# A change to a kernel

A Trainium2 kernel in raw Bass. Each change is traced through the code before it is run; then its result is given, and at the end why.

## The inputs

The reference program's inputs, by name, type and shape:

~~~text
x: float32 [3125, 256]
src: int32 [50000]
dst: int32 [50000]
edge_attr_16: float32 [50000, 16]
edge_type_3: int32 [50000]
node_type_6: int32 [3125]
L0_gnn_Wk: float32 [6, 256, 256]
L0_gnn_bk: float32 [6, 256]
L0_gnn_Wq: float32 [6, 256, 256]
L0_gnn_bq: float32 [6, 256]
L0_gnn_Wv: float32 [6, 256, 256]
L0_gnn_bv: float32 [6, 256]
L0_gnn_relation_pri: float32 [3, 8]
L0_gnn_Wa: float32 [3, 32, 32]
L0_gnn_Wm: float32 [3, 32, 32]
L0_gnn_ln_g: float32 [256]
L0_gnn_ln_b: float32 [256]
L0_mix_Wqkv: float32 [768, 256]
L0_mix_ln1_g: float32 [256]
L0_mix_ln1_b: float32 [256]
L0_mix_W1: float32 [256, 256]
L0_mix_b1: float32 [256]
L0_mix_W2: float32 [256, 256]
L0_mix_b2: float32 [256]
L0_mix_ln2_g: float32 [256]
L0_mix_ln2_b: float32 [256]
L0_ffn_attention_mask: float32 [8, 1, 1, 128]
L0_ffn_wr: float32 [256, 1]
L0_ffn_br: float32 [1]
L0_ffn_w1: float32 [256, 1024]
L0_ffn_b1: float32 [1024]
L0_ffn_w2: float32 [1024, 256]
L0_ffn_b2: float32 [256]
~~~

## The kernel

This version passes the check below. Parts that the changes do not touch are left out, as marked.

~~~python
from contextlib import ExitStack
import numpy as np
import concourse.bass as bass
import concourse.mybir as mybir
F32 = mybir.dt.float32
I32 = mybir.dt.int32
BF16 = mybir.dt.bfloat16
ALU = mybir.AluOpType
ACT = mybir.ActivationFunctionType
AX = mybir.AxisListType.X
ds = bass.ds
P = 128
# ... lines 13 to 15 left out
NTY, ETY = 6, 3
TH = ETY * H
# ... lines 18 to 22 left out
EG = 4
BT = 2 * EG
NB = -(-E // (P * BT))
ET = NB * BT
NG = ET // EG
NHG = 2 * NG
RING = 7
RING_BIG = RING - 1
QRING = 4
KRING = 2
WN = 21
KW = WN * ETY
NPASS = -(-N // (2 * WN))
ERAW = -(-ET // P)
UN, CG = 6, 3
MIX_PARTS = [(t, min(2, NT - t)) for t in range(0, NT, 2)]
HP = P // 2
SEARCH_AT = 6
SEARCH_STEPS = 4 + NT + 4
SELECT_STEPS = 1 + C + 1 + 4
NU = -(-NG // UN)
# ... lines 44 to 69 left out
def build(nc, a, out):
    def scratch(name, shape, dt=F32):
        return nc.dram_tensor(name, shape, dt, kind="Internal").ap()
    kv_d = scratch("kv_scratch", (NP + NS * P, 2 * D))
    q_d = scratch("q_scratch", (NP + NS * P, ETY * D))
    xn_d = scratch("xn_scratch", (NP, D))
# ... lines 76 to 82 stand in the diff
        def sb(name, shape, dt=F32):
            return ctx.enter_context(nc.sbuf_tensor(name, shape, dt))
        class Arena:
            def __init__(self, name, size):
# ... lines 87 to 89 left out
            def take(self, *shape):
                n = int(np.prod(shape))
                v = self.t[:, self.at:self.at + n]
                self.at += n
                assert self.at <= self.size, self.at
                if len(shape) == 2:
                    return v.rearrange("p (a b) -> p a b", b=shape[1])
                if len(shape) == 3:
                    return v.rearrange("p (a b c) -> p a b c", b=shape[1], c=shape[2])
                if len(shape) == 4:
                    return v.rearrange("p (a b c d) -> p a b c d", b=shape[1], c=shape[2], d=shape[3])
                return v
        ident = sb("ident", [P, P])
        identb = sb("identb", [P, P], BF16)
# ... lines 104 to 116 left out
        bd_m = sb("bd_m", [P, ETY, P])
        iota_n = sb("iota_n", [P, 1])
        nhalf = sb("nhalf", [P, NT])
        kvd = sb("kvd", [P, C, 132])
        src_i = sb("src_i", [P, ET], I32)
        dstf = sb("dstf", [P, ET])
        typf = sb("typf", [P, ET], BF16)
        keyb = sb("keyb", [P, ET], BF16)
        mask3 = sb("mask3", [P, ET, ETY], BF16)
        valid = sb("valid", [P, ET], BF16)
# ... lines 127 to 137 left out
        big = Arena("big", NG * C * 2 * KW + RING_BIG * EG * 2 * D)
        edge = Arena("edge", 7808)
# ... lines 140 to 145 left out
        bd_a = big.take(C, ETY, HP)
        wkvT = big.take(C, 2 * D)
        mix_at = big.at
        raw = big.take(3 * ERAW * P).bitcast(I32).rearrange("p (a b c) -> p a b c", b=ERAW, c=P)
        rawf = big.take(3, ERAW * P)
        rel = big.take(ET)
        inw = big.take(ET)
        base0 = big.take(NHG)
        next0 = big.take(NHG)
        past = big.take(ET)
        rel_end = big.at
        iota_pi = big.take(1).bitcast(I32)
        iota_p = big.take(1)
        lanes_i = big.take(P).bitcast(I32)
        lanes = big.take(P)
        hmask = big.take(132)
        tri = big.take(P)
        key_rows = big.take(ERAW, P // 2).rearrange("p a b -> p (a b)").bitcast(BF16).rearrange("p (b c) -> p b c", c=P)
        slot_i = big.take(NS).bitcast(I32)
        slot_j = big.take(NS)
        typ_i = big.take(P).bitcast(I32)
        typ_t = big.take(P)
        is_ty = big.take(NTY, NT)
        before_ty = big.take(NTY, NT)
        total_ty = big.take(NTY, NT)
# ... lines 171 to 223 left out
        tab_q = edge.take(2, ETY * D)
        xr = edge.take(2, D)
        edge.reset()
        big.reset()
        ustore = big.take(NG, C, 2 * KW)
# ... lines 229 to 235 stand in the diff
        qwin = edge.take(QRING, D)
        s3 = edge.take(2, (BT + 1) * TH)
        ex = edge.take(2, BT * TH)
        mx = edge.take(2, P)
        ysum = edge.take(D)
        neg_key = edge.take(ET)
# ... lines 242 to 245 left out
        fb_s = big.take(ET, H)
        fb_s3 = big.take(ET, TH)
        fb_qi = big.take(ET).bitcast(I32)
        fb_idx = big.take(BT).bitcast(I32)
        fb_idq = big.take(BT).bitcast(I32)
        big.reset(kv_at + 2 * EG * 2 * D)
        fb_q = big.take(BT, D)
        fb_f = big.take(ET)
        fb_in = big.take(ET)
        big.reset(kv_at + 4 * EG * 2 * D)
        fb_w = big.take(ET, H)
# ... lines 257 to 262 left out
        fb_v = big.take(BT, D)
        fb_oh = big.take(BT, KW + 1)
        rows_c = edge.take(NT, D)
        selT = edge.take(C, ETY, P)
# ... lines 267 to 281 left out
        stg = [big.take(C, ETY, UN * RW) for _ in range(2)]
        keep = big.take(2, UN // CG, D)
        fsp = big.take(C, ETY, NG)
        FSP_FREE = max(g for g in range(NG) if g % RING == (big.at - 1 - kv_at) // (EG * 2 * D)) + 1
# ... lines 286 to 309 left out
        psum = ctx.enter_context(nc.psum_tensor("ps", [P, 8 * 512], F32))
        ps = [psum[:, i * 512:(i + 1) * 512] for i in range(8)]
# ... lines 312 to 325 left out
        def settle(eng):
            eng.sem_inc(settled[0], 1)
# ... lines 328 to 360 left out
        def at_least(eng, event, count):
            if count > 0:
                eng.wait_ge(event, count)
        def halves(v):
            return v.rearrange("p (g k) -> p g k", k=2)
        def window_marks(c, dve, dist_t, in_t):
            c(dve.scalar_tensor_tensor(in_t, dist_t, 0.0, valid[:, :], ALU.is_ge, ALU.mult))
            c(dve.scalar_tensor_tensor(in_t, dist_t, float(WN), in_t, ALU.is_lt, ALU.mult))
            c(dve.scalar_tensor_tensor(dist_t, dist_t, float(ETY), typf[:, :], ALU.mult, ALU.add))
            c(dve.scalar_tensor_tensor(dist_t, dist_t, 1.0, in_t, ALU.add, ALU.mult))
            c(dve.tensor_scalar(keyb[:, :], dist_t, -1.0, None, ALU.add))
        def type_marks(c, dve, in_t, tmp):
            for t in range(ETY):
# ... lines 374 to 384 left out
        s_xnst, s_padst = sem("xn_stored"), sem("padding_stored")
# ... lines 386 to 393 left out
        s_keys = sem("keys_by_rows")
# ... lines 395 to 412 left out
        with nc.Block() as block:
            @block.sync
            def _(sp):
# ... lines 416 to 428 left out
                full, per = (ERAW - 1) * P * P, ERAW - 1
                rest = (E - full) // P
                tail = E - full - rest * P
                for j, name in enumerate(("src", "dst", "edge_type_3")):
                    flat_d = a[name]
                    sp.dma_start(raw[:, j, 0:per, :], flat_d[0:full].rearrange("(b r c) -> r b c", r=P, c=P)
                                 ).then_inc(s_edges, 16)
                    sp.dma_start(raw[0:rest, j, per, :], flat_d[full:full + rest * P].rearrange("(r c) -> r c", c=P)
                                 ).then_inc(s_edges, 16)
                    sp.dma_start(raw[rest:rest + 1, j, per, 0:tail],
                                 flat_d[full + rest * P:E].rearrange("(r c) -> r c", r=1)).then_inc(s_edges, 16)
                sp.dma_start(wqT[:, :, :], qkv[:, :, 0:D]).then_inc(s_wq, 16)
                for n, name in enumerate(("L0_gnn_Wk", "L0_gnn_Wv", "L0_gnn_Wq")):
# ... lines 442 to 444 left out
                for n, name in enumerate(("L0_gnn_bk", "L0_gnn_bv")):
                    for y in range(NTY):
                        sp.dma_start(kv_bias[:, y, n * D:(n + 1) * D], a[name][y:y + 1, :].to_broadcast([P, D])
                                     ).then_inc(s_bias, 16)
                sp.dma_start(pri[:, :], a["L0_gnn_relation_pri"].rearrange("(r t) h -> r (t h)", r=1).to_broadcast([P, TH])
                             ).then_inc(s_bias, 16)
                for name in mix_vecs:
                    sp.dma_start(vecs[name][:, :], a[name].rearrange("(r d) -> r d", r=1).to_broadcast([P, D])
# ... lines 453 to 458 left out
                                 a["L0_gnn_Wm"].rearrange("t d k -> d t k")).then_inc(s_bd, 16)
                sp.dma_start(b1c[:, :], a["mix_b1_cols"]).then_inc(s_vec, 16)
                sp.dma_start(ln1g[:, :], a["mix_ln1_g_cols"]).then_inc(s_vec, 16)
                sp.dma_start(ln1b[:, :], a["mix_ln1_b_cols"]).then_inc(s_vec, 16)
# ... lines 463 to 471 stand in the diff
                def load_x(t):
                    if t is None:
                        return
                    seen(sp, m_out, t.at(-2))
                    n = P if t.t < NT - 1 else LAST
                    sp.dma_start(xr[0:n, t.k, :], x_d[t.t * P:t.t * P + n, :]).then_inc(m_xin[t.k], 16)
                def keep_mix(t):
# ... lines 479 to 481 left out
                    if t.t == 2:
                        for name in late_vecs:
                            sp.dma_start(vecs[name][:, :], a[name].rearrange("(r d) -> r d", r=1).to_broadcast([P, D])
                                         ).then_inc(s_late, 16)
                        sp.dma_start(wr[:, :], a["L0_ffn_wr"].rearrange("(r d) o -> r (d o)", r=1).to_broadcast([P, D])
                                     ).then_inc(s_late, 16)
                        sp.dma_start(br[:, :], a["L0_ffn_br"].rearrange("(r d) -> r d", r=1).to_broadcast([P, 1])
                                     ).then_inc(s_late, 16)
                        sp.dma_start(fb1[:, :], a["ffn_b1_cols"]).then_inc(s_late, 16)
                load_x(Tile(0, 0, NT))
# ... lines 492 to 498 stand in the diff
            @block.gpsimd
            def _(pool):
                c = Chain(pool, pc)
                pool.memset(raw[:, 0:2, ERAW - 1, :], 0)
                pool.memset(raw[:, 2, ERAW - 1, :], ETY)
# ... lines 504 to 519 left out
                pool.tensor_copy(identb[:, :], ident[:, :])
                pool.tensor_copy(iota_p, iota_pi).then_inc(s_const, 1)
                c(pool.memset(valid[:, :], 1.0))
                c(pool.affine_select(out=valid[:, :], in_=valid[:, :], compare_op=ALU.is_ge, fill=0.0, base=E - 1,
                                     pattern=[[-P, ET]], channel_multiplier=-1))
# ... lines 525 to 531 left out
                pool.sem_inc(s_const2, 1)
# ... lines 533 to 608 left out
            def _(act):
                def normalise(t):
# ... lines 611 to 614 left out
                    act.activation(rows[:, t, :], rows[:, t, :], ACT.Identity, bias=nmr_all[:, t:t + 1],
# ... lines 616 to 627 left out
                for t in range(NT):
                    front(t + 1)
                    act.wait_ge(k_ps, t + 1)
                    at_least(act, exp_done, t - 1)
                    act.activation(kmin[:, t % 2, :], ps[2 + t % 2][:, 0:D], ACT.Relu, scale=-1.0).then_inc(min_done, 1)
                    at_least(act, kf_done, t - 1)
# ... lines 634 to 658 left out
                def q_out(t):
# ... lines 660 to 663 left out
                    for hf in range(2):
                        ins = act.activation(tab_q[:, t.k, :].rearrange("p (t c h n) -> p c t h n", c=C, h=2, n=HP)
                                             [:, :, :, hf, :],
                                             ps[3 + hf][:, 0:C * ETY * HP].rearrange("p (c t n) -> p c t n", c=C, t=ETY),
# ... lines 668 to 676 left out
                def centre(t):
# ... lines 678 to 682 left out
                    act.activation(xh[:, t.k, :], tx[:, t.k, :], ACT.Identity, bias=nmr[:, t.k:t.k + 1],
# ... lines 684 to 693 left out
                def affine(t):
# ... lines 695 to 698 left out
                    for ch in range(C):
                        ins = act.activation(x1T[:, t.t % 3, ch * P:(ch + 1) * P], ps[6][:, ch * P:(ch + 1) * P], ACT.Identity,
                                             bias=ln1b[:, ch:ch + 1], scale=ln1g[:, ch:ch + 1])
                    ins.then_inc(m_x1, 1)
                def gelu(t):
# ... lines 704 to 707 left out
                    for j in range(C):
                        ins = act.activation(hT[:, t.k, j * P:(j + 1) * P], ps[7][:, j * P:(j + 1) * P], ACT.Gelu,
                                             bias=b1c[:, j:j + 1])
# ... lines 711 to 721 left out
            def _(pe):
# ... lines 723 to 729 left out
                def front(t):
# ... lines 731 to 733 left out
                    at_least(pe, cols_done, t - 1)
# ... lines 735 to 746 left out
                def turn_edges(j, turn):
                    pe.wait_ge(s_rawf, 1)
                    at_least(pe, s_edge, turn)
                    for b in range(ERAW):
                        r = min(P, ET - b * P)
# ... lines 752 to 755 left out
                for t in range(NT):
# ... lines 757 to 759 left out
                    at_least(pe, kf_done, t - 1)
# ... lines 761 to 774 left out
                    if t == 15:
                        pe.wait_ge(s_marked, 1)
                        pe.wait_ge(s_tiled, 1)
                        for j in range(NT):
                            n = P if j < NT - 1 else LAST
                            ins = pe.matmul(ps[4][:, 0:2 * NS], lane_of[0:n, j, :], slot_of_node[0:n, j, :],
                                            start=(j == 0), stop=(j == NT - 1))
                        ins.then_inc(s_permT, 1)
                    if t == 18:
# ... lines 784 to 791 stand in the diff
                        pe.wait_ge(s_keys, 3)
                        pe.matmul(ps[7][:, 0:1], ones[:, :], bad[:, 0:1], start=True, stop=True).then_inc(s_badall, 1)
                back(NT - 2)
                back(NT - 1)
                def turn_in(t):
# ... lines 797 to 803 left out
                def by_type(t):
# ... lines 805 to 810 left out
                    for ch in range(C):
                        for hf in range(2):
                            r = slice(hf * HP, (hf + 1) * HP)
                            ins = pe.matmul(ps[3 + hf][:, ch * ETY * HP:(ch + 1) * ETY * HP], qT[r, t.k, ch * P:(ch + 1) * P],
# ... lines 815 to 918 left out
            def _(dve):
# ... lines 920 to 966 left out
                def positions():
                    c(dve.tensor_tensor(before_ty, before_ty, scan[at], ALU.add))
                    c(dve.tensor_tensor(before_ty, before_ty, total_ty, ALU.subtract))
                    c(dve.scalar_tensor_tensor(before_ty,
                                               start_f[:, 0:NTY].rearrange("p (y t) -> p y t", t=1).to_broadcast([P, NTY, NT]),
# ... lines 972 to 979 left out
                    dve.sem_inc(s_pos, 1)
                def mark_tiles():
                    c(dve.tensor_tensor(in_tile, slot_j.rearrange("p (t j) -> p t j", t=1).to_broadcast([P, NT, NS]),
                                        tile_f.rearrange("p (t j) -> p t j", j=1).to_broadcast([P, NT, NS]), ALU.is_equal))
                    dve.tensor_tensor(slot_of_node[:, :, 0:NS], in_tile, lanes[:, 1:NT + 1].rearrange("p (t j) -> p t j", j=1)
                                      .to_broadcast([P, NT, NS]), ALU.mult)
# ... lines 986 to 991 left out
                def bases():
# ... lines 993 to 995 left out
                    dve.sem_inc(s_edge, 1)
                    dve.tensor_copy(base_i[:, :], base0)
                    dve.tensor_scalar(base_q[:, :], base0, float(ETY), None, ALU.mult)
                    dve.tensor_scalar(iota_n[0:64, :], iota_p[0:64, :], -1.0, None, ALU.mult)
                    dve.tensor_scalar(iota_n[64:P, :], iota_p[64:P, :], -1.0, 64.0, ALU.mult, ALU.add)
                def distances():
                    c(dve.tensor_tensor(halves(rel), halves(dstf[:, :]),
                                        base0.rearrange("p (g k) -> p g k", k=1).to_broadcast([P, NHG, 2]), ALU.subtract))
                    c(dve.memset(next0, -BIG))
                    c(dve.tensor_tensor(next0[:, 0:NHG - 1], base0[:, 1:NHG], base0[:, 0:NHG - 1], ALU.subtract))
                def beyond():
                    c(dve.tensor_tensor(halves(past), halves(rel),
                                        next0.rearrange("p (g k) -> p g k", k=1).to_broadcast([P, NHG, 2]), ALU.is_gt))
                    c(dve.tensor_tensor(past, past, valid[:, :], ALU.mult))
                def outside():
# ... lines 1011 to 1015 left out
                    dve.sem_inc(s_bad, 1)
                def slots():
# ... lines 1018 to 1026 left out
                    dve.sem_inc(s_perm, 1)
                def scaled_blocks():
# ... lines 1029 to 1034 left out
                    for ch in (1, 0):
                        for hf in range(2):
                            r = slice(hf * HP, (hf + 1) * HP)
                            h = 4 * ch + 2 * hf
                            c(dve.tensor_tensor(bd_a[r, ch, :, :].rearrange("p t (h d) -> p t h d", d=DK),
                                                bd_a[r, 0, :, :].rearrange("p t (h d) -> p t h d", d=DK),
                                                pri[r, :].rearrange("p (t h d) -> p t h d", t=ETY, d=1)
                                                [:, :, h:h + 2, :].to_broadcast([HP, ETY, 2, DK]), ALU.mult))
                    dve.sem_inc(s_pri, 1)
# ... lines 1044 to 1046 left out
                for t in range(NT):
                    at_least(dve, acc_done, t - 1)
# ... lines 1049 to 1067 left out
                    if t == 7:
                        dve.wait_ge(s_eT, 1)
                        dve.tensor_copy(dstf[:, :], ps[7][:, 0:ET]).then_inc(s_edge, 1)
# ... lines 1071 to 1075 left out
                    if t == 11:
                        dve.wait_ge(s_eT, 2)
                        dve.tensor_copy(typf[:, :], ps[7][:, 0:ET]).then_inc(s_edge, 1)
                        dve.wait_ge(s_edge, 3)
                    if t == 12:
                        beyond()
                    if t == 13:
                        dve.wait_ge(s_eT, 3)
                        dve.tensor_copy(src_i[:, :], ps[7][:, 0:ET]).then_inc(s_edge, 1)
                    if t == 14:
                        window_marks(c, dve, rel, inw)
                        dve.sem_inc(s_keys, 1)
                    if t == 16:
                        type_marks(c, dve, inw, rel)
                    if t == 17:
                        slots()
                    if t == 18:
                        outside()
                    if t == 20:
# ... lines 1095 to 1101 stand in the diff
                        c(dve.tensor_scalar(bad[:, 1:2], ps[7][:, 0:1], 1.0, float(NPASS - 1), ALU.min, ALU.mult))
                        c(dve.tensor_scalar(npass_i[:, :], bad[:, 1:2], 1.0, None, ALU.add))
                scaled_blocks()
                dve.wait_ge(s_state, 4)
# ... lines 1106 to 1108 left out
                dve.sem_inc(s_kvd, 1)
# ... lines 1110 to 1119 left out
                def q_bias_in(t, ty):
# ... lines 1121 to 1125 left out
                    dve.tensor_tensor(qT[:, t.k, :].rearrange("p (o n) -> p o n", n=P),
                                      ps[0][:, 0:C * P].rearrange("p (o n) -> p o n", n=P),
                                      q_bias[:, ds(ty, 1), :].rearrange("p a (o n) -> p (a o) n", n=1)
                                      .to_broadcast([P, C, P]), ALU.add).then_inc(g_qc, 1)
# ... lines 1130 to 1145 left out
                def attend(t):
# ... lines 1147 to 1154 left out
                    cm(dve.tensor_tensor(tx[:, t.k, :].rearrange("p (c h d) -> p c h d", c=C, d=DK),
                                         t3d[:, :, 0:P].rearrange("p c (h d) -> p c h d", d=DK),
                                         den[:, t.k, :].rearrange("p (c h d) -> p c h d", c=C, d=1).to_broadcast([P, C, 4, DK]),
# ... lines 1158 to 1196 left out
            kin = [sem(f"key_rows_in{k}") for k in range(KRING)]
            ab, oh, oc, qd, pr, sc, ms, yd, ye, ud, ue = (sem(n) for n in (
# ... lines 1199 to 1217 left out
            own_rows = {NG - 3: dist, NG - 2: ohT[:, 1, :], NG - 1: ohT[:, 0, :]}
# ... lines 1219 to 1222 left out
            scr = ps[3][:, 0:2 * BT * H].rearrange("p (u k) -> p u k", u=2)
            wgt = ps[3][:, 2 * BT * H:4 * BT * H].rearrange("p (u k) -> p u k", u=2)
            qr_ps = [psum[:, (4 + 2 * u) * 512:(6 + 2 * u) * 512] for u in range(2)]
            fac_ps = [ps[7][:, 0:ETY * NB], ps[0][:, 0:ETY * NB]]
            def in_range(g):
                return 0 <= g < NG
# ... lines 1229 to 1231 left out
            def _(sp):
                def q_window(g):
                    s, u = g % QRING, g // QRING
                    at_least(sp, qd, g - QRING + 1)
# ... lines 1236 to 1249 stand in the diff
                q_window(0)
# ... lines 1251 to 1257 stand in the diff
                with sp.If(n > 1):
                    sp.wait_ge(fb_d, 16 * (NB + 1))
                    sp.wait_ge(fb_p, 1)
                    with sp.Fori(0, NPASS) as r:
                        for hg in range(2):
                            with sp.Fori(0, NB) as b:
                                sp.wait_ge(fb_k, (2 * r + hg) * NB + b + 1)
# ... lines 1265 to 1268 left out
            def _(pool):
                def rows_of(g):
                    s = g % RING
                    at_least(pool, yd, g - RING + 1)
                    for k in range(EG):
                        e = EG * g + k
# ... lines 1275 to 1288 left out
                pool.sem_inc(s_fresh, 1)
                c(pool.memset(selT, 0.0))
                for ch in range(C):
                    v = selT[:, ch, :, :].rearrange("p t (g d) -> p t g d", d=DK)
                    c(pool.affine_select(out=v, in_=v, compare_op=ALU.not_equal, fill=1.0, base=-4 * ch,
                                         pattern=[[-H, ETY], [-1, 4], [0, DK]], channel_multiplier=1))
# ... lines 1295 to 1300 left out
                with pool.If(n > 1):
# ... lines 1302 to 1305 left out
                    with pool.Fori(0, NB) as b:
# ... lines 1307 to 1309 left out
                        pool.tensor_copy(fb_idx, src_i[:, ds(b * BT, BT)]).then_inc(fb_l, 1)
                        pool.tensor_copy(fb_idq, fb_qi[:, ds(b * BT, BT)]).then_inc(fb_l, 1)
                        pool.wait_ge(fb_l, 2 * b + 2)
                        settle(pool)
                        for k in range(BT):
                            pool.indirect_dma_start(kv[:, k // EG, k % EG, :], None, kv_d[0:N, :],
                                                    bass.IndirectOffsetOnAxis(ap=fb_idx[:, k:k + 1], axis=0)
                                                    ).then_inc(fb_b, 16)
                            pool.indirect_dma_start(fb_q[:, k, :], None, q_rows[0:N * ETY, :],
                                                    bass.IndirectOffsetOnAxis(ap=fb_idq[:, k:k + 1], axis=0)
                                                    ).then_inc(fb_b, 16)
                    pool.iota(tail_i[:, :], pattern=[[H_AT[1] * WN, 2]], base=W_AT, channel_multiplier=WN)
                    pool.iota(node_i3[:, :], pattern=[[P, NT]], base=0, channel_multiplier=1).then_inc(fb_v3, 1)
            @block.scalar
            def _(act):
# ... lines 1325 to 1334 stand in the diff
                def onehots(g):
                    if not in_range(g):
                        return
                    if g == 0:
                        act.wait_ge(s_im, 1)
                        act.wait_ge(s_nk, 1)
                    at_least(act, oc, g)
                    for hg in range(2):
                        for k in range(2):
                            e = EG * g + 2 * hg + k
                            ins = act.activation(gap[:, 2 * k + hg, :], iota_m, ACT.Abs, bias=neg_key[:, e:e + 1])
                    ins.then_inc(gp, 1)
                    at_least(act, yd, g - RING + 1)
                    act.wait_ge(gp, g + 1)
                    act.activation(oneh[:, g % RING, :, :].rearrange("p k m -> p (k m)"), gap.rearrange("p a m -> p (a m)"),
                                   ACT.Relu, bias=ones[:, 0:1], scale=-1.0).then_inc(oc, 1)
                def exponentials(b):
                    if not in_range(2 * b):
                        return
                    act.wait_ge(sbt, b + 1)
                    at_least(act, zz, b - 1)
                    at_least(act, ws, b - 1)
                    act.activation(ex[:, b % 2, :], s3[:, b % 2, 0:BT * TH], ACT.Exp).then_inc(exd, 1)
                def keep_rows(g):
                    if not in_range(g):
# ... lines 1360 to 1365 left out
                def keep_sums(g):
                    if not in_range(g):
# ... lines 1368 to 1392 left out
                def factors_exp(k):
                    act.wait_ge(mr, NB + k)
                    act.activation(fexp[0:TH, :], mall[0:TH, :], ACT.Exp, bias=mneg[0:TH, :]).then_inc(exd, 1)
                def spread_factors(k, ch):
                    act.wait_ge(mB, NB + C * (k - 1) + ch + 1)
                    act.activation(fsp[:, ch, :, :].rearrange("p t (b u) -> p (t b) u", u=2),
                                   fac_ps[ch].rearrange("p (a u) -> p a u", u=1).to_broadcast([P, ETY * NB, 2]),
# ... lines 1400 to 1415 left out
                with act.If(n > 1):
                    act.wait_ge(s_zk, 1)
                    act.sem_inc(fb_d, 16)
                    with act.Fori(0, NB) as b:
                        act.wait_ge(fb_b, 16 * 2 * BT * (b + 1))
# ... lines 1421 to 1429 left out
            def _(pe):
                def target_rows(g):
                    if not in_range(g):
# ... lines 1433 to 1436 left out
                    at_least(pe, pr, g - 1)
                    for k in range(2):
                        for hg in range(2):
                            ins = pe.matmul(qr_ps[g % 2][:, (2 * hg + k) * D:(2 * hg + k + 1) * D],
                                            ohT[64 * hg:64 * hg + 64, g % 2, k * P:(k + 1) * P],
                                            qwin[64 * hg:64 * hg + 64, s, :], start=True, stop=True)
                    ins.then_inc(qd, 1)
                def window_sums(g):
                    if not in_range(g):
# ... lines 1446 to 1450 left out
                    else:
                        at_least(pe, ue, g)
                    s = g % RING
                    for k in range(2):
                        for hg in range(2):
                            ins = pe.matmul(sums_of(g)[64 * hg:64 * hg + 64, :], oneh[:, s, k, hg * 64:hg * 64 + 64],
                                            kv_slots[s][:, 2 * hg + k, D:2 * D], start=(k == 0), stop=(k == 1))
                    ins.then_inc(yd, 1)
                def turn_sums(g):
                    if not in_range(g):
# ... lines 1461 to 1466 left out
                def totals(b):
                    if not in_range(2 * b):
# ... lines 1469 to 1474 left out
                def turn_maxima(b):
                    if not in_range(2 * b):
                        return
                    pe.wait_ge(mxd, b + 1)
                    at_least(pe, mr, b)
                    pe.transpose(ps[1][:, 0:P], mx[:, b % 2, :], ident[:, :]).then_inc(mT, 1)
                def spread_maxima(b):
                    if not in_range(2 * b):
                        return
                    pe.wait_ge(mr, b + 1)
                    at_least(pe, sbt, b)
                    pe.matmul(mB_ps, mall[0:TH, b:b + 1].to_broadcast([TH, P]), ident[0:TH, 0:TH],
# ... lines 1487 to 1523 left out
                def factors_by_row(k):
                    pe.wait_ge(ws, NB + k)
                    for ch in range(C):
                        for t in range(ETY):
# ... lines 1528 to 1540 left out
                with pe.If(n > 1):
# ... lines 1542 to 1544 left out
                    pe.matmul(mB_ps, fb_mT[0:TH, :].to_broadcast([TH, P]), ident[0:TH, 0:TH],
# ... lines 1546 to 1549 left out
                    with pe.Fori(0, NPASS) as r:
                        for hg in range(2):
                            with pe.Fori(0, NB) as b:
                                pe.wait_ge(fb_i, (2 * r + hg) * NB + b + 1)
                                for ch in range(C):
                                    for k in range(BT):
                                        ins = pe.matmul(sum_ps[:, ch * 64:ch * 64 + 64], fb_v[:, k, ch * P:(ch + 1) * P],
                                                        fb_oh[:, k, :], start=(k == 0), stop=(k == BT - 1))
# ... lines 1558 to 1563 left out
            def _(dve):
                c = Chain(dve, vd)
                def products(g):
                    if not in_range(g):
# ... lines 1568 to 1574 left out
                def head_sums(g):
                    if not in_range(g):
                        return
                    dve.wait_ge(pr, g + 1)
                    dve.tensor_reduce(scr[:, g // 2 % 2, (g % 2) * EG * H:(g % 2 + 1) * EG * H].rearrange("p (k h) -> p k h", h=H),
                                      kv_slots[g % RING][:, :, 0:D].rearrange("p k (h d) -> p k h d", d=DK), AX, ALU.add
                                      ).then_inc(sc, 1)
                def tiles_by_type(b):
                    return s3[:, b % 2, 0:BT * TH].rearrange("p (k j) -> p k j", j=TH)
                def mark(b):
                    if not in_range(2 * b):
                        return
                    dve.wait_ge(sc, 2 * b + 2)
                    at_least(dve, exd, b - 1)
                    dve.tensor_tensor(s3[:, b % 2, 0:BT * TH].rearrange("p (k t h) -> p k t h", t=ETY, h=H),
                                      scr[:, b % 2, :].rearrange("p (k t h) -> p k t h", t=1, h=H).to_broadcast([P, BT, ETY, H]),
                                      mask3[:, BT * b:BT * (b + 1), :].rearrange("p k (t h) -> p k t h", h=1)
                                      .to_broadcast([P, BT, ETY, H]), ALU.add).then_inc(mk, 1)
                def maxima(b):
                    if not in_range(2 * b):
                        return
                    dve.wait_ge(mk, b + 1)
                    at_least(dve, mT, b - 1)
                    dve.tensor_reduce(mx[:, b % 2, 0:TH], s3[:, b % 2, :].rearrange("p (k j) -> p j k", j=TH), AX, ALU.max
                                      ).then_inc(mxd, 1)
                def maximum(b):
                    if not in_range(2 * b):
# ... lines 1602 to 1604 left out
                def subtract(b):
                    if not in_range(2 * b):
# ... lines 1607 to 1609 left out
                    dve.tensor_tensor(v, v, mB_ps.rearrange("p (k j) -> p k j", k=1).to_broadcast([P, BT, TH]), ALU.subtract
                                      ).then_inc(sbt, 1)
                def weights(b):
                    if not in_range(2 * b):
                        return
                    dve.wait_ge(exd, b + 1)
                    dve.tensor_reduce(wgt[:, b % 2, :].rearrange("p (k h) -> p k h", h=H),
                                      ex[:, b % 2, :].rearrange("p (k t h) -> p k h t", t=ETY, h=H), AX, ALU.add
                                      ).then_inc(ws, 1)
                def messages(g):
                    if not in_range(g):
# ... lines 1621 to 1623 left out
                    dve.tensor_tensor(v, v, wgt[:, g // 2 % 2, (g % 2) * EG * H:(g % 2 + 1) * EG * H]
                                      .rearrange("p (k h d) -> p k h d", h=H, d=1).to_broadcast([P, EG, H, DK]), ALU.mult
# ... lines 1626 to 1628 left out
                dve.memset(s3[:, 0, BT * TH:(BT + 1) * TH], EMPTY)
                dve.memset(s3[:, 1, BT * TH:(BT + 1) * TH], EMPTY)
                c(dve.memset(mx, 0.0))
                dve.sem_inc(s_ed, 1)
                dve.tensor_scalar(neg_key, keyb[:, :], -1.0, None, ALU.mult).then_inc(s_nk, 1)
                dve.wait_ge(s_ni, 1)
                dve.tensor_copy(iota_m, iota_mi).then_inc(s_im, 1)
                def float_bases(chain):
                    chain(dve.memset(base_f[:, NHG:NHG + 1], 8191.0))
                    chain(dve.tensor_copy(base_f[:, 0:NHG], base_i[:, :]))
                    dve.sem_inc(s_ed, 1)
# ... lines 1640 to 1743 left out
                with dve.If(n > 1):
# ... lines 1745 to 1747 left out
                    dve.sem_inc(fb_c, 1)
                    c1(dve.tensor_scalar(fb_in, typf[:, :], float(ETY - 1), None, ALU.min))
                    c1(dve.scalar_tensor_tensor(fb_f, dstf[:, :], float(ETY), fb_in, ALU.mult, ALU.add))
                    dve.tensor_copy(fb_qi, fb_f).then_inc(fb_a, 1)
                    c2.start = 0
                    with dve.Fori(0, NB) as b:
                        dve.wait_ge(fb_b, 16 * 2 * BT * (b + 1))
# ... lines 1755 to 1758 left out
                        dve.tensor_reduce(fb_s[:, ds(b * BT, BT), :], k_rows.rearrange("p k (h d) -> p k h d", d=DK), AX,
# ... lines 1760 to 1762 left out
                    c1(dve.tensor_tensor(fb_s3.rearrange("p e (t h) -> p e t h", h=H),
                                         fb_s.rearrange("p e (t h) -> p e t h", t=1).to_broadcast([P, ET, ETY, H]),
                                         mask3[:, :, :].rearrange("p e (t h) -> p e t h", h=1).to_broadcast([P, ET, ETY, H]),
# ... lines 1766 to 1771 left out
                    dve.tensor_tensor(fb_s3, fb_s3, mB_ps.rearrange("p (e j) -> p e j", e=1).to_broadcast([P, ET, TH]),
# ... lines 1773 to 1775 left out
                    dve.tensor_reduce(fb_w, fb_s3.rearrange("p e (t h) -> p e h t", t=ETY), AX, ALU.add)
# ... lines 1777 to 1780 left out
                    dve.tensor_copy(mall[0:TH, :], fb_mT[0:TH, :].to_broadcast([TH, NB]))
# ... lines 1782 to 1786 left out
                    dve.sem_inc(fb_k, 1)
                    dve.sem_inc(fb_p, 1)
                    with dve.Fori(0, NPASS) as r:
                        for hg in range(2):
                            cw.turn(2 * r + hg, 9)
# ... lines 1792 to 1796 left out
                            with dve.Fori(0, NB) as b:
                                i = (2 * r + hg) * NB + b
                                dve.wait_ge(fb_h, 16 * (i + 1))
                                settle(dve)
                                dve.tensor_tensor(fb_oh, fb_iota.rearrange("p (k m) -> p k m", k=1).to_broadcast([P, BT, KW + 1]),
                                                  keyb[:, ds(b * BT, BT)].rearrange("p (k m) -> p k m", m=1)
                                                  .to_broadcast([P, BT, KW + 1]), ALU.is_equal)
                                v = fb_v.rearrange("p k (h d) -> p k h d", d=DK)
                                dve.tensor_tensor(v, v, fb_w[:, ds(b * BT, BT), :].rearrange("p k (h d) -> p k h d", d=1)
                                                  .to_broadcast([P, BT, H, DK]), ALU.mult).then_inc(fb_i, 1)
# ... lines 1807 to 1811 left out
                            dve.wait_ge(fb_k, (2 * r + hg + 1) * NB + 1)
                            settle(dve)
                            cw(dve.tensor_copy(
                                ustore[:, ds(r, 1), :, hg * KW:(hg + 1) * KW].rearrange("p a c k -> p (a c) k"),
# ... lines 1816 to 1852 left out
            def scale(eng, k, ch):
                n, g0 = unit_groups(k), k * UN
                return eng.tensor_tensor(stg[k % 2][:, ch, :, 0:n * RW].rearrange("p t (g m) -> p t g m", g=n),
                                         ustore[:, g0:g0 + n, ch, :].rearrange("p g (m t) -> p t g m", t=ETY),
                                         fsp[:, ch, :, g0:g0 + n].rearrange("p t (g m) -> p t g m", m=1)
                                         .to_broadcast([P, ETY, n, RW]), ALU.mult)
# ... lines 1859 to 1878 left out
            def _(sp):
# ... lines 1880 to 1901 left out
                def load_xn(t):
                    at_least(sp, ad, t - GR + 1)
# ... lines 1904 to 1908 left out
                for k in range(NU):
                    sp.wait_ge(ck_kept, chunks_through(k))
                    ck0 = k * (UN // CG)
                    full = sum(1 for ck in range(ck0, chunks_through(k)) if chunk_groups(ck) == CG)
                    if full:
                        sp.dma_start(agg_d[W_AT + ck0 * CR:W_AT + (ck0 + full) * CR, :].rearrange("(c p) d -> p c d", p=CR),
                                     keep[0:CR, k % 2, 0:full, :]).then_inc(ck_st[k % 2], 16)
# ... lines 1916 to 1948 left out
            def _(pool):
# ... lines 1950 to 1970 left out
                def gather(t):
                    if t >= NT:
                        return
                    at_least(pool, g1, t - GR + 1)
# ... lines 1975 to 2012 left out
            def _(act):
                act.wait_ge(s_fresh, 1)
                for ck in range(NCK):
                    k, n = ck // (UN // CG), chunk_groups(ck) * RW
                    act.wait_ge(ck_ps, ck + 1)
                    at_least(act, ck_st[k % 2], 16 * (k // 2))
# ... lines 2019 to 2035 left out
                def gelu(p, q):
                    w = nodes_in(p)
                    at_least(act, y_in, period(p - 1)[0] if p else 0)
                    act.wait_ge(h_ps, p * NQ + q + 1)
                    for j in range(FS):
                        f = q * FS + j
                        ins = act.activation(fh[:, p % 2, f, 0:w], hslot[q % 2][:, j * GT * P:j * GT * P + w],
                                             ACT.Gelu_apprx_tanh, bias=fb1[:, f:f + 1])
# ... lines 2044 to 2058 left out
            def _(pe):
# ... lines 2060 to 2068 left out
                for ck in range(NCK):
# ... lines 2070 to 2072 left out
                    at_least(pe, ck_kept, ck - 3)
                    for ch, scaled in enumerate((sc_first, sc_second)):
                        pe.wait_ge(scaled, k + 1)
                        for t in range(ETY):
                            ins = pe.matmul(ps[4 + ck % 4][0:n, ch * P:(ch + 1) * P], stg[k % 2][:, ch, t, at:at + n],
                                            bd_m[:, t, :], start=(t == 0), stop=(t == ETY - 1))
# ... lines 2079 to 2359 left out
~~~

## The check

Each version is built for the chip and then run in the instruction-level simulator with its race detector on. The run must end, and the outputs must be finite and agree with the reference within bounds. A version can fail by a data race, a semaphore race, a deadlock, NaN or inf, wrong values, a read of memory that it has not written, or a refusal by the build. The simulator fills memory that was never written with NaN and refuses most reads of bytes that still belong to an earlier tile. The race detector takes semaphore waits and drains, with what follows from them, as order. Queue order serves between TensorE's matmuls and transposes, except in the row-tile case below; on another engine it does not order a compute instruction's write after an earlier compute instruction's read, whatever the distance. It also counts as data races, when nothing orders them, two engines on one PSUM bank and 32-partition quadrant, reads included; two matmuls from different row tiles of one tiling mode into one bank and quadrant; and two Pool instructions in which different Q7 cores both read or both write the same 16 partitions, the cores being counted from each operand's start partition. A wait on an engine's compute instruction covers its earlier compute instructions. Most reads of SBUF or PSUM bytes last written under another tensor's name are refused, padding included.

## Change 1, to the kernel above

~~~diff
--- before.py
+++ after.py
@@ -76,7 +76,7 @@
     mix_d = scratch("mix_scratch", (NP, D))
     agg_d = scratch("agg_scratch", (AR, D))
     v_d = scratch("edge_v_scratch", (NB, P, BT * D))
-    key_d = scratch("key_scratch", (ET, P), BF16)
+    key_d = scratch("key_scratch", (2, ET // 2, P), BF16)
     x_d = a["x"]
     q_rows = q_d.rearrange("n (t d) -> (n t) d", d=D)
     with ExitStack() as ctx:
@@ -229,7 +229,7 @@
         kv_at = big.at
         kv = big.take(RING_BIG, EG, 2 * D)
         kv_slots = [kv[:, s, :, :] for s in range(RING_BIG)] + [wmix[:, :].rearrange("p (k d) -> p k d", k=EG)]
-        keyr = edge.take(KRING, P * 2).rearrange("p a b -> p (a b)").bitcast(BF16).rearrange("p (b u j) -> p b u j", u=2, j=2 * P)
+        keyr = edge.take(KRING, BT * P // 2).rearrange("p a b -> p (a b)").bitcast(BF16).rearrange("p (b j) -> p b j", j=BT * P)
         ohT = edge.take(2, 2 * P)
         dist = edge.take(2 * P)
         oneh = edge.take(RING, 2, P)
@@ -463,9 +463,12 @@
                 sp.dma_start(w1T[:, :, :], a["mix_W1T"].rearrange("(c p) o -> p c o", p=P)).then_inc(s_vec, 16)
                 sp.dma_start(w2T[:, :, :], a["mix_W2T"].rearrange("(c p) o -> p c o", p=P)).then_inc(s_vec, 16)
                 sp.wait_ge(s_keys, 3)
-                for j in range(ERAW):
-                    r = min(P, ET - j * P)
-                    sp.dma_start(key_d[j * P:j * P + r, :], key_rows[0:r, j, :]).then_inc(s_padst, 16)
+                for hg in range(2):
+                    full, r = ET // P, ET % P // 2
+                    sp.dma_start(key_d[hg, 0:full * HP, :].rearrange("(j p) c -> p j c", p=HP),
+                                 key_rows[hg * HP:(hg + 1) * HP, 0:full, :]).then_inc(s_padst, 16)
+                    sp.dma_start(key_d[hg, full * HP:full * HP + r, :], key_rows[hg * HP:hg * HP + r, full, :]
+                                 ).then_inc(s_padst, 16)
                 sp.wait_ge(xn_done, NT)
                 for t in range(ETY):
                     sp.dma_start(q_d[N:NP, t * D:(t + 1) * D], rows[LAST:P, NT - 1, :]).then_inc(s_padst, 16)
@@ -492,7 +495,7 @@
                 flat(NT, keep_mix)
                 seen_all(sp, m_st, NT, 16)
                 sp.wait_ge(s_late, 16 * N_LATE)
-                sp.wait_ge(s_padst, 16 * (ETY + ERAW))
+                sp.wait_ge(s_padst, 16 * (ETY + 4))
                 sp.sem_inc(s_end, 1)
                 seen_all(sp, g_qout, NS, 16)
                 sp.sem_inc(s_end, 1)
@@ -784,8 +787,10 @@
                         pe.wait_ge(s_keys, 1)
                         for j in range(ERAW):
                             r = min(P, ET - j * P)
-                            ins = pe.matmul(ps[7][0:r, j * P:(j + 1) * P], keyb[:, j * P:j * P + r], identb[:, :],
-                                            start=True, stop=True)
+                            v = keyb[:, j * P:j * P + r].rearrange("p (a h k) -> p a h k", h=2, k=2)
+                            for hg in range(2):
+                                ins = pe.matmul(ps[7][hg * HP:hg * HP + r // 2, j * P:(j + 1) * P], v[:, :, hg, :],
+                                                identb[:, :], start=True, stop=True)
                         ins.then_inc(s_keys, 1)
                     if t == NT - 3:
                         pe.wait_ge(s_bad, 1)
@@ -1095,7 +1100,9 @@
                         dve.wait_ge(s_keys, 2)
                         for j in range(ERAW):
                             r = min(P, ET - j * P)
-                            ins = dve.tensor_copy(key_rows[0:r, j, :], ps[7][0:r, j * P:(j + 1) * P])
+                            for hg in range(1 if r == P else 2):
+                                v = slice(0, P) if r == P else slice(hg * HP, hg * HP + r // 2)
+                                ins = dve.tensor_copy(key_rows[v, j, :], ps[7][v, j * P:(j + 1) * P])
                         ins.then_inc(s_keys, 1)
                     if t == NT - 1:
                         dve.wait_ge(s_badall, 1)
@@ -1236,14 +1243,14 @@
                     for hg in range(2):
                         at = sp.value_load(base_q[0:1, 2 * g + hg:2 * g + hg + 1])
                         sp.dma_start(qwin[64 * hg:64 * hg + 64, s, :], q_rows[ds(at, 64), :]).then_inc(qin[s], 16)
-                def keys(b):
-                    if not in_range(2 * b):
-                        return
-                    s = b % KRING
-                    at_least(sp, ab, 2 * (b - KRING) + 2)
-                    rows_b = key_d[BT * b:BT * (b + 1), :].rearrange("(u h k) c -> h u (k c)", u=2, h=2)
+                def keys(q):
+                    if not in_range(4 * q):
+                        return
+                    s, n = q % KRING, min(BT, ET // 2 - BT * q)
+                    at_least(sp, ab, 4 * (q - KRING) + 4)
                     for hg in range(2):
-                        sp.dma_start(keyr[64 * hg:64 * hg + 64, s, :, :], rows_b[hg:hg + 1, :, :].to_broadcast([64, 2, 2 * P])
+                        rows_q = key_d[hg:hg + 1, BT * q:BT * q + n, :].rearrange("h e c -> h (e c)")
+                        sp.dma_start(keyr[64 * hg:64 * hg + 64, s, 0:n * P], rows_q.to_broadcast([64, n * P])
                                      ).then_inc(kin[s], 16)
                 sp.wait_ge(s_end, 2)
                 keys(0)
@@ -1251,7 +1258,8 @@
                 q_window(1)
                 keys(1)
                 for b in range(1, NB):
-                    keys(b + 1)
+                    if b % 2 == 0:
+                        keys(b // 2 + 1)
                     q_window(2 * b)
                     q_window(2 * b + 1)
                 n = passes_of(sp)
@@ -1325,10 +1333,10 @@
                 def distances(g):
                     if not in_range(g):
                         return
-                    b = g // 2
-                    act.wait_ge(kin[b % KRING], 32 * (b // KRING + 1))
+                    q = g // 4
+                    act.wait_ge(kin[q % KRING], 32 * (q // KRING + 1))
                     at_least(act, oh, g)
-                    act.activation(dist, keyr[:, b % KRING, g % 2, :], ACT.Abs, bias=iota_n[:, :]).then_inc(ab, 1)
+                    act.activation(dist, keyr[:, q % KRING, g % 4 * 2 * P:(g % 4 + 1) * 2 * P], ACT.Abs, bias=iota_n[:, :]).then_inc(ab, 1)
                     at_least(act, qd, g - 1)
                     act.wait_ge(ab, g + 1)
                     act.activation(ohT[:, g % 2, :], dist, ACT.Relu, bias=ones[:, 0:1], scale=-1.0).then_inc(oh, 1)
~~~

### Trace

1. Hunks, in order.
 - `key_d` goes from `(ET, P)` to `(2, ET // 2, P)`, bf16 in DRAM.
 - `keyr` goes from `take(KRING, P * 2)` to `take(KRING, BT * P // 2)`. The edge tiles after it move up.
 - SP's stores of `key_rows` become two per half, on `s_padst`.
 - The wait on `s_padst` becomes `16 * (ETY + 4)`.
 - PE's turn of `keyb` becomes two matmuls per block into `ps[7]`, on partitions 0 and 64.
 - DVE's copy of `ps[7]` to `key_rows` splits for a short block.
 - SP's `keys(b)` becomes `keys(q)`, with `kin`, `ab` and a partial last slot.
 - The calling loop issues keys on even b only.
 - ACT's `distances` reads by quarter `q = g // 4`.

2. Edge order. `onehots` uses `e = EG * g + 2 * hg + k`, so e = 4g + 2hg + k. The view `"p (a h k)"` with h=2, k=2 gives local e = 4a + 2h + k, and `v[:, :, hg, :]` lists 2a + k. A full block has a = 0..31, so 64 rows per half, put at partitions hg·64 + 2a + k. ET is a multiple of BT = 8, so a tail r divides by 4. The keys of group g, half hg, become row 2g + k of `key_d[hg]`, because block j begins at j·64 and 32 groups fill it. The DMA's `"(j p) c -> p j c"` with p=HP gives exactly j·64 + p.

3. Are the two matmuls legal and free of collision? Both have K = 128, so one row tile. M is at most 64, with outputs at partitions 0 and 64. The Trainium skill's TensorE page takes the column tile from the output's start partition, at 0/32/64/96, so both starts are allowed. The halves occupy quadrants 0–1 and 2–3. `start=True` clears bits only in the bank and quadrants written, and each matmul is its own group, so nothing accumulates wrongly. For a short block M = r/2, still at most 60. The stationary operand is [P, r/4, 2] with steps 4 and 1: dim 0 steps partitions and later dims step elements, as the SBUF page asks. Whether the builder's matmul takes a three-dimensional stationary operand is not shown by a printed line, so a small doubt stays.

4. DVE copy. For r = 128 it reads all of `ps[7]`'s 128 partitions, all written. For a tail it reads `hg * HP` to `hg * HP + r // 2`, exactly the rows the two matmuls wrote. The old 0:r range would have crossed unwritten partitions; the split avoids that. Starts 0 and 64 are quadrant starts. The count of `s_keys` stays: window marks 1, PE's last matmul 2, DVE's last copy 3. SP waits for 3 and PE waits for 3 before it reuses `ps[7]`.

5. Stores. `full, r = ET // P, ET % P // 2`. If r were 0, the second DMA would be empty and `key_rows[.., full, :]` would be out of range. E is left out; the other branch of the DVE copy, `r == P else 2`, treats a short block as expected. A bound: `ps[7][:, 0:ET]` sits in a 512-column bank, so ET ≤ 512 and ERAW ≤ 4. The name `full` is reused after the edge loads that used it, so no later printed use in this function suffers. Four DMAs each add 16, and ETY more stores of `q_d` follow: 16·(ETY + 4) matches. `s_end` rises only after that wait, and the phase-2 SP waits `s_end` 2 before `keys(0)`, so DRAM bytes land before being read.

6. Slot contents. `keyr` per slot holds BT·P = 1024 bf16 = 512 fp32 words, matching `BT * P // 2`. `rows_q` is [1, n·P] broadcast to 64 partitions, into `keyr[64*hg.., s, 0:n*P]`. `distances(g)` reads (g % 4)·256 to +256: rows 2g and 2g + 1 of the half. For g = 0 that is elements 0–255, for g = 3 768–1023, for g = 4 slot 1 at 0. For the last quarter n = ET/2 − 8q is twice the number of groups left, so the last group ends at n·P. No unwritten byte is read.

7. Semaphores. Each quarter adds 32 to `kin[q % 2]`; ACT waits 32·(q // 2 + 1). Can quarter q + 2 add to the same semaphore before quarter q is consumed? `at_least(sp, ab, 4 * (q - KRING) + 4)` for q = 2 needs ab ≥ 4, so groups 0..3 have read slot 0, and those reads followed the full 32. For q = 3, ab ≥ 8 frees slot 1. No mixed count arises, and the write after read is ordered.

8. Deadlock? The new loop at b = 2 issues `keys(2)`, waiting ab ≥ 4; the old `keys(3)` there waited 2·(3 − 2) + 2 = 4. At b = 4, `keys(3)` waits ab ≥ 8, as did old `keys(5)`. By b = 2, windows 0..3 have been issued. Distance 3 waits oh ≥ 3, and the relu of group 2 waits qd ≥ 1, which needs only window 0. Keys for groups 0..7 are already issued. In general `keys(q)` at b = 2q − 2 needs groups through 4q − 5, whose keys and windows were issued. At odd b a wait has vanished; `q_window` keeps its own `at_least(sp, qd, g - QRING + 1)`. For coverage, the last q is ceil(NB/2) − 1, and the largest even b ≤ NB − 1 issues at least that; excess calls return at `in_range(4 * q)`.

9. Space. Growth is 512 words, 2 KiB. With C = 2, D = 256, H = 8: 1024 + 512 + 256 + 1792 + 1024 + 432 + 384 + 256 + 256 = 5936 words, plus `neg_key` ET ≤ 512 gives 6448. Lines 242–245 are left out; if `gap` and the two 64-wide iotas are there, add 384, giving 6832. That is below 7808 by more than 900 words, so `Arena`'s assert closes.

10. Does the shift make new aliases? `selT` follows `rows_c` at `edge.take(NT, D)`, and Pool clears it in phase 2 while late groups may still read `neg_key`. If the arena is reset to 0 just before, `selT` starts at 256·NT. `rows_c` plus `selT` within 7808 allows NT ≤ 27, hence a start up to 6912. At NT = 27 the 6832 bound clears it; at a smaller NT the top of phase 2 could reach it. The resets and NT are left out, so this cannot be decided. Likewise, phase-1 edge tiles overlapped by shifted phase-2 tiles depend on unprinted lines.

11. ACT operand: a contiguous bf16 [128, 256] slice into `dist`, 256 fp32, with a [P, 1] bias. It starts at an element multiple, so it is legal.

12. Weighing: every printed index, count and wait agrees, so a pass is forecast. The riskiest new access is the reuse of a `keyr` slot by `keys(q)`, closed by `at_least(sp, ab, 4 * (q - KRING) + 4)`. The remaining doubt is the shifted arena against `selT` (a race), then the three-dimensional stationary operand and a zero tail (a refusal).

Verdict before the run: it passes the check (chance of passing: 75 in 100).

### Result

The version was refused by the build.

~~~text
AssertionError: matmul: the stationary operand (lhsT) lowers to [[392, 128], [4, 32], [1, 2]], which must be a [K, M] pattern with exactly one free dimension (got 3 dims including the partition dim); slice or rearrange lhsT so its free dims merge (the compiler back end: "RHS AP can only have one free dimension")
  line 2365, in kernel: build(nc, args, out)
  line 724, in build: @block.tensor
  line 792, in _: ins = pe.matmul(ps[7][hg * HP:hg * HP + r // 2, j * P:(j + 1) * P], v[:, :, hg, :],
~~~

## Trying a fix

Step 3 raised this as a doubt but forecast acceptance. The message reads `v[:, :, hg, :]` as `[[392, 128], [4, 32], [1, 2]]`: 392 is the row of `keyb`, so ET = 392; 32 is a and 2 is k. Four edges separate successive pairs, so the two free dims cannot merge, and the stationary operand takes one. The change's `"p (a h k)"` view set this off. A repair has to make each half contiguous before PE reads it, while `keyb` keeps its order for `neg_key` and the fallback. `key_rows` holds ERAW·P = 512 elements and has no printed use before PE's turn is copied back, so DVE can reorder into it there. Splitting by k instead would need more stores and another `s_padst` count.

~~~diff
--- before.py
+++ after.py
@@ -788,7 +788,7 @@
                         for j in range(ERAW):
                             r = min(P, ET - j * P)
-                            v = keyb[:, j * P:j * P + r].rearrange("p (a h k) -> p a h k", h=2, k=2)
+                            v = key_rows.rearrange("p b c -> p (b c)")[:, 0:ET].rearrange("p (h e) -> p h e", h=2)
                             for hg in range(2):
-                                ins = pe.matmul(ps[7][hg * HP:hg * HP + r // 2, j * P:(j + 1) * P], v[:, :, hg, :],
+                                ins = pe.matmul(ps[7][hg * HP:hg * HP + r // 2, j * P:(j + 1) * P], v[:, hg, j * HP:j * HP + r // 2],
                                                 identb[:, :], start=True, stop=True)
                         ins.then_inc(s_keys, 1)
@@ -1090,4 +1090,7 @@
                     if t == 14:
                         window_marks(c, dve, rel, inw)
+                        c(dve.tensor_copy(key_rows.rearrange("p b c -> p (b c)")[:, 0:ET]
+                                          .rearrange("p (h a k) -> p h a k", h=2, k=2),
+                                          keyb[:, :].rearrange("p (a h k) -> p h a k", h=2, k=2)))
                         dve.sem_inc(s_keys, 1)
                     if t == 16:
~~~

Each stationary operand becomes one run of 64 elements, or 4 in the tail, within a half of 196. The reorder precedes `s_keys` 1; DVE overwrites `key_rows` only after `s_keys` 2, so PE's reads come first, and no count changes. Two risks stay: an unprinted tile may share `key_rows` at this earlier time, and the larger `keyr` may move late tiles under `selT`. Both rest on left-out lines, so a pass is likelier than not. Chance of passing: 76 in 100.

The patched version failed with a data race.

~~~text
RaceCondition: Single-core race (core 0)
WRITE(edge) without proper synchronization with prior op WRITE(edge) which is Activation instruction #1278, but this WRITE is only synchronized with Activation instructions through #1274.
Prior Instruction I-11866 : ACT Activation wait:S[s1_onehot]>=93 out=[dt.float32@edge_set+6456:[[7808, 128], [1, 64]]] in=[dt.float32@edge_set+6328:[[7808, 128], [1, 64]], dt.float32@edge_set+6308:[[7808, 128], [1, 1]], 1, 0] func=ActivationFunctionType.Abs 
Current Instruction I-9882 :  PL Memset out=[dt.float32@edge_set+6400:[[7808, 128], [1, 768]]] mode=Const constant=0  update:S[s1_edge_pool_step]++1
~~~

### A second try, on top of the first

The first fault is gone: the build accepts the matmuls, and the doubt of step 10 now shows. The current instruction is Pool's clearing of `selT`, at 6400 of `edge` and 768 wide; the prior one is ACT's write of 64 words at 6456. Recounted with ET = 392, `neg_key` covers 5936 to 6327; 6308 is its column 372, the first of group 93 in `onehots`. So 6456 begins `gap`, 256 words to 6711. Before the change every start was 512 lower: `gap` ended at 6199, below `selT`. The longer `keyr` set this off. Pool needs order after the last read of `gap`, which `oc` counts to NG. Moving tiles would depend on left-out arena lines; a wait on `oc` needs none.

~~~diff
--- before.py
+++ after.py
@@ -1299,4 +1299,5 @@
                 pool.sem_clear(range(table_sems[0].num, table_sems[-1].num + 1))
                 pool.sem_inc(s_fresh, 1)
+                pool.wait_ge(oc, NG)
                 c(pool.memset(selT, 0.0))
                 for ch in range(C):
~~~

The relu that raises `oc` to NG is the last reader of `gap`, and earlier `onehots` waited on `s_im`, so the former uses of the overlapped words come first. The printed waits of `onehots` need only `yd`, `gp`, `oc` and early constants, none of them after this point on Pool, so a deadlock is unlikely. `oc` gains no increment. What remains is another alias of the shifted tiles in left-out lines that this race hid. Chance of passing: 85 in 100.

The patched version passed the check.

The run confirms both tries together under the check; it was not a run on a chip. The patch cures the race and keeps the change, but gives up overlap between clearing `selT` and the late `onehots`. That no unprinted tile shares `key_rows` earlier was a guess at left-out lines. "A repair has to make each half contiguous" is too strong: one free dimension may keep a constant step. No other printed place needs mending.

## Why change 1 failed

The build's message gives the first rule: a stationary operand has exactly one free dimension, so two must merge (outer step = inner step × inner count); here 4 ≠ 1 · 2. The old unit-step slice of `keyb` met it. The second rule is the race detector's: a write over bytes another engine wrote needs a wait or a drain that orders the two. Before the change, placement alone kept `gap` and `selT` apart.

On a chip. The build refuses this version, so no program exists and nothing reaches a chip.

The trace in hindsight. Step 3 met the place and let it go. It wrote the operand down as "[P, r/4, 2] with steps 4 and 1", supported it with the SBUF page's rule on partitions, and closed with "a small doubt stays". That rule tells where an operand's partitions come from, not how many free dimensions a matmul accepts. The view's steps could have been tested for merging before any run.

Step 12 named both faults among its remaining doubts, `selT` first, yet forecast a pass. The access it called riskiest, the reuse of a `keyr` slot, was not where either fault lay. With ET = 392, step 5's zero tail closes: ET % P = 8, so r = 4. Step 9's bound of 6832 becomes 6712. Step 10 saw that a smaller NT would let the top of phase 2 reach `selT`. The second run decides it: a start of 6400 is 256 · 25, so NT = 25 if the arena is reset to 0, as step 10 supposes.

To carry over. When a change feeds a regrouped view to a matmul as its stationary operand, write out the steps and counts left after indexing, and check that the free dimensions merge into one (outer step = inner step × inner count). When it also lengthens an arena tile, look for each later tile that comes to overlap another tile still in use, and for the wait or drain that orders their accesses.
